# A change to a kernel

A Trainium2 kernel in Tile for eight cores. Each change is traced through the code before it is run; then its result is given, and at the end why.

## The inputs

From the reference program:

~~~python
kernel_name = 'mk_adaln_d1_jaxref_r8_888ff4'
~~~

The reference program's inputs, by name, type and shape, before any split over the cores:

~~~text
L0_attn_x: bfloat16 [1, 2048, 256]
L0_attn_rms_w: bfloat16 [256]
L0_attn_wq: bfloat16 [256, 256]
L0_attn_wk: bfloat16 [256, 64]
L0_attn_wv: bfloat16 [256, 64]
L0_attn_wo: bfloat16 [256, 256]
L0_ffn_gate_weight: bfloat16 [16, 256]
L0_ffn_e_score_correction_bias: bfloat16 [16]
L0_ffn_gate_w: bfloat16 [16, 128, 256]
L0_ffn_up_w: bfloat16 [16, 128, 256]
L0_ffn_down_w: bfloat16 [16, 256, 128]
L0_ffn_sh_gate_w: bfloat16 [256, 256]
L0_ffn_sh_up_w: bfloat16 [256, 256]
L0_ffn_sh_down_w: bfloat16 [256, 256]
L0_c: bfloat16 [1, 256]
L0_wmod: bfloat16 [256, 1536]
~~~

## The kernel

This version passes the check below.

~~~python
import ml_dtypes
import numpy as np
import concourse.bass as bass
from concourse import mybir
A = mybir.AluOpType
F = mybir.ActivationFunctionType
X = mybir.AxisListType.X
BF = mybir.dt.bfloat16
F32 = mybir.dt.float32
HF = mybir.dt.float16
AX8 = ("core_a", "core_b", "hbm")
NEG = -1e30
def input_shard_spec():
    return {
        "L0_ffn_gate_w": (AX8, None, None),
        "L0_ffn_up_w": (AX8, None, None),
        "L0_ffn_down_w": (AX8, None, None),
        "L0_ffn_sh_gate_w": (AX8, None),
        "L0_ffn_sh_up_w": (AX8, None),
        "L0_ffn_sh_down_w": (AX8, None),
    }
def _tables():
    d = np.arange(16)
    inv = 1.0 / 10000.0 ** (np.arange(0, 16, 2) / 16.0)
    sgn = np.where(d % 2 == 0, -1.0, 1.0)
    rope = np.zeros((8, 128, 896), np.float32)
    mask = np.zeros((8, 128, 288 + 512), np.float32)
    i = np.arange(32)[:, None]
    for c in range(8):
        pos = 256 * c - 64 + np.arange(320)
        ang = np.maximum(pos, 0)[None, :] * inv[d // 2][:, None]
        cos, sin = np.cos(ang), np.sin(ang) * sgn[:, None]
        q = np.concatenate([0.25 * cos[:, 64:], -0.25 * sin[:, 64:]], 0)
        rope[c, :, 0:256] = np.tile(q, (4, 1))
        rope[c, :, 256:576] = np.tile(cos, (8, 1))
        rope[c, :, 576:896] = np.tile(np.concatenate([sin, -sin], 0), (4, 1))
        jj = np.arange(96)[None, :]
        for v in range(3):
            ok = (jj >= i) & (jj <= i + 64)
            if c == 0 and v < 2:
                ok = ok & (jj >= 64 - 32 * v)
            mask[c, :, 96 * v : 96 * v + 96] = np.tile(np.where(ok, 0.0, NEG), (4, 1))
        j = np.arange(128)[None, :]
        for v in range(2):
            for t in range(2):
                qi = 32 * t + i
                ok = (j >= qi) & (j <= qi + 64)
                if c == 0 and v == 0:
                    ok = ok & (j >= 64)
                o = 288 + (v * 2 + t) * 128
                mask[c, :, o : o + 128] = np.tile(np.where(ok, 0.0, NEG), (4, 1))
    ident = np.eye(128, dtype=np.float32)
    onehot = np.tile(np.eye(32, dtype=np.float32), (4, 4))
    const = np.concatenate([ident, onehot], 1)
    b = ml_dtypes.bfloat16
    return rope.astype(np.float16), mask.astype(b), const.astype(b)
def kernel(tc, ins, outs):
    nc = tc.nc
    S, V, G, T, SP = nc.scalar, nc.vector, nc.gpsimd, nc.tensor, nc.sync
    x_d = ins["L0_attn_x"][0]
    out = outs[0]
    rope_np, mask_np, const_np = _tables()
    rope_d = nc.inline_tensor(rope_np, name="rope_t")
    mask_d = nc.inline_tensor(mask_np, name="mask_t")
    const_d = nc.inline_tensor(const_np, name="const_t")
    with (
        tc.sbuf_pool(name="sb", bufs=1) as sb,
        tc.sbuf_pool(name="wk", bufs=3) as wk,
        tc.psum_pool(name="ps", bufs=8) as ps,
        tc.tile_pool(name="dr", bufs=1, space=bass.MemoryType.DRAM) as dr,
    ):
        def bank(name, dt=F32):
            return ps.tile([128, 512 if dt == F32 else 1024], dt, name=name, tag="bk")
        def sbt(shape, dt, name):
            return sb.tile(shape, dt, name=name)
        warm = sbt([128, 512], BF, "warm")
        G.memset(warm[:], 0.0)
        epsln = sbt([128, 2], F32, "epsln")
        G.memset(epsln[:, 0:1], 1e-5)
        G.memset(epsln[:, 1:2], 1e-6)
        mhalf = sbt([128, 1], F32, "mhalf")
        G.memset(mhalf[:], -0.5)
        onesm = sbt([128, 128], BF, "onesm")
        G.memset(onesm[:], 1.0 / 256.0)
        xh = sbt([128, 256], BF, "xh")
        G.memset(xh[64:128, :], 0.0)
        gs8 = sbt([128, 2, 8], F32, "gs8")
        G.memset(gs8[:], NEG)
        vaug = sbt([128, 4, 4, 17], HF, "vaug")
        G.memset(vaug[:], 1.0)
        S.preload_act_table_set("natural_log_exp_and_others")
        pid = SP.partition_id()
        xt = sbt([128, 2, 256], BF, "xt")
        const = sbt([128, 256], BF, "const")
        crt = sbt([128, 2], BF, "crt")
        rmt = sbt([128, 2], BF, "rmt")
        gwn = sbt([32, 128], BF, "gwn")
        wmod = sbt([128, 2, 1536], BF, "wmod")
        wm_d = ins["L0_wmod"].rearrange("(c p) n -> p c n", p=128)
        natg = sbt([128, 2, 256], BF, "natg")
        natu = sbt([128, 2, 256], BF, "natu")
        natd = sbt([128, 2, 2, 128], BF, "natd")
        nats = sbt([96, 256], BF, "nats")
        wq = sbt([128, 2, 256], BF, "wq")
        wkb = sbt([128, 2, 64], BF, "wkb")
        wvb = sbt([128, 2, 64], BF, "wvb")
        wo = sbt([128, 2, 256], BF, "wo")
        rope = sbt([128, 896], HF, "rope")
        mask = sbt([128, 800], BF, "mask")
        biasb = sbt([128, 16], BF, "biasb")
        S.dma_start(out=wmod[:, :, 0:512], in_=wm_d[:, :, 0:512])
        S.dma_start(out=crt[:], in_=ins["L0_c"].rearrange("o (c p) -> p (o c)", p=128))
        S.dma_start(out=const[:], in_=const_d[:])
        SP.dma_start(out=xt[:], in_=x_d[bass.ds(pid * 256, 256), :].rearrange("(t p) f -> p t f", p=128))
        SP.dma_start(out=xh[0:64, :], in_=x_d[bass.ds(((pid + 7) % 8) * 256 + 192, 64), :])
        SP.dma_start(out=rmt[:], in_=ins["L0_attn_rms_w"].rearrange("(c p) -> p c", p=128))
        SP.dma_start(out=wkb[:], in_=ins["L0_attn_wk"].rearrange("(c p) n -> p c n", p=128))
        SP.dma_start(out=wq[:], in_=ins["L0_attn_wq"].rearrange("(c p) n -> p c n", p=128))
        SP.dma_start(out=rope[:], in_=rope_d[bass.ds(pid, 1)].rearrange("o p w -> (o p) w"))
        SP.dma_start(out=wvb[:], in_=ins["L0_attn_wv"].rearrange("(c p) n -> p c n", p=128))
        SP.dma_start(out=natg[:], in_=ins["L0_ffn_gate_w"].rearrange("n f h -> f n h"))
        SP.dma_start(out=natu[:], in_=ins["L0_ffn_up_w"].rearrange("n f h -> f n h"))
        SP.dma_start(out=wmod[:, :, 512:1536], in_=wm_d[:, :, 512:1536])
        SP.dma_start(out=mask[:], in_=mask_d[bass.ds(pid, 1)].rearrange("o p w -> (o p) w"))
        SP.dma_start(out=nats[0:32, :], in_=ins["L0_ffn_sh_gate_w"][:])
        SP.dma_start(out=nats[32:64, :], in_=ins["L0_ffn_sh_up_w"][:])
        SP.dma_start(out=nats[64:96, :], in_=ins["L0_ffn_sh_down_w"][:])
        SP.dma_start(out=natd[:], in_=ins["L0_ffn_down_w"].rearrange("n (c p) f -> p n c f", p=128))
        SP.dma_start(out=wo[:], in_=ins["L0_attn_wo"].rearrange("(c p) n -> p c n", p=128))
        SP.dma_start(out=gwn[:], in_=ins["L0_ffn_gate_weight"].rearrange("n (c p) -> (n c) p", p=128))
        SP.dma_start(
            out=biasb[:], in_=ins["L0_ffn_e_score_correction_bias"][:].partition_broadcast(128)
        )
        ident = const[:, 0:128]
        idh = sbt([128, 128], HF, "idh")
        onehot = const[:, 128:256]
        wpkA = sbt([128, 1216], BF, "wpkA")
        wpkB = sbt([128, 512], BF, "wpkB")
        wallA = sbt([128, 8, 1216], BF, "wallA")
        wallB = sbt([128, 8, 512], BF, "wallB")
        fin = [sbt([128, 256], BF, f"fin{t}") for t in range(2)]
        every = [sbt([128, 8, 256], BF, f"every{t}") for t in range(2)]
        with tc.collective(
            replica_groups=[list(range(8))],
            shared_outs=[wallA[:], wallB[:], every[0][:], every[1][:]],
            sems=4,
        ) as cc, tc.manual_schedule(
            engines={mybir.EngineType.PE, mybir.EngineType.Activation, mybir.EngineType.DVE, mybir.EngineType.Pool}
        ):
            wps = bank("wps")
            def spin(k, n=256):
                for _ in range(k):
                    T.matmul(wps[:, 0:n], lhsT=warm[:, 0:128], rhs=warm[:, 0:n], start=True, stop=True)
            spin(11)
            ec = sbt([128, 2], F32, "ec")
            cs = sbt([128, 2], HF, "cs")
            S.activation(out=ec[:], in_=crt[:], func=F.Exp, scale=-1.0)
            S.activation(out=ec[:], in_=ec[:], func=F.Ln, bias=1.0)
            S.activation(out=ec[:], in_=ec[:], func=F.Exp, scale=-1.0)
            for c in range(2):
                S.mul(cs[:, c : c + 1], crt[:, c : c + 1], ec[:, c : c + 1])
            modp = bank("modp")
            for k, j in enumerate((0, 1, 2, 3)):
                for c in range(2):
                    T.matmul(modp[:, k : k + 1], lhsT=wmod[:, c, j * 128 : j * 128 + 128], rhs=cs[:, c : c + 1], start=c == 0, stop=c == 1)
            spin(6)
            st = sbt([128, 3, 6], F32, "st")
            mv = sbt([128, 3, 2], F32, "mv")
            for k, src in enumerate((xt[:, 0, :], xt[:, 1, :], xh[:])):
                V.bn_stats(out=st[:, k, :], in_=src)
            for k in range(3):
                V.bn_aggr(out=mv[:, k, :], in_=st[:, k, :])
            rstd = sbt([128, 3], F32, "rstd")
            S.activation(out=rstd[:], in_=mv[:, :, 1], func=F.Ln, bias=epsln[:, 0:1])
            S.activation(out=rstd[:], in_=rstd[:], func=F.Exp, scale=-0.5)
            xc = sbt([128, 3, 256], HF, "xc")
            dg = sbt([128, 3, 128], HF, "dg")
            for k, src in enumerate((xt[:, 0, :], xt[:, 1, :], xh[:])):
                V.tensor_scalar(out=xc[:, k, :], in0=src, scalar1=mv[:, k, 0:1], scalar2=None, op0=A.subtract)
            moda = sbt([128, 2, 2], F32, "moda")
            modr = sbt([128, 2, 2], F32, "modr")
            V.tensor_copy(out=moda[:, 0, :], in_=modp[:, 0:2])
            V.tensor_scalar(out=moda[:, 1, :], in0=modp[:, 2:4], scalar1=1.0, scalar2=None, op0=A.add)
            V.tensor_tensor(out=modr[:], in0=moda[:], in1=rmt[:].unsqueeze(1).broadcast_to([128, 2, 2]), op=A.mult)
            for k in range(3):
                V.tensor_scalar(out=dg[:, k, :], in0=ident, scalar1=rstd[:, k : k + 1], scalar2=None, op0=A.mult)
            wqA = sbt([128, 4, 2, 4, 2, 16], HF, "wqA")
            wkA = sbt([128, 2, 2, 4, 2, 16], HF, "wkA")
            wks = wkb[:].rearrange("p c (g d) -> p (c g) d", g=4)
            wkd = wkA[:].rearrange("p a c g u d -> p a u (c g) d")
            for a in range(2):
                G.tensor_copy(out=wkd[:, a, a], in_=wks)
                for e in range(2):
                    G.tensor_copy(out=wkd[:, a, 1 - a, :, e::2], in_=wks[:, :, 1 - e :: 2])
            wqs = wq[:].rearrange("p c (g r d) -> p r (c g) d", g=4, r=4)
            wqd = wqA[:].rearrange("p r c g s d -> p s r (c g) d")
            G.tensor_copy(out=wqd[:, 0], in_=wqs)
            V.tensor_copy(out=wqd[:, 1], in_=wqs)
            G.tensor_copy(out=idh[:], in_=ident)
            biasp = sbt([128, 16], F32, "biasp")
            G.tensor_scalar(out=biasp[:], in0=biasb[:], scalar1=0.5, scalar2=None, op0=A.add)
            zT = [bank(f"zT{c}") for c in range(2)]
            for c in range(2):
                cc_ = slice(c * 128, c * 128 + 128)
                T.matmul(zT[c][:, 64:192], lhsT=xc[:, 0, cc_], rhs=dg[:, 0, :], start=True, stop=True)
                T.matmul(zT[c][:, 192:320], lhsT=xc[:, 1, cc_], rhs=dg[:, 1, :], start=True, stop=True)
                T.matmul(zT[c][:, 0:64], lhsT=xc[0:64, 2, cc_], rhs=dg[0:64, 2, 0:64], start=True, stop=True)
            pw0 = bank("pw0", BF)
            for n in range(2):
                for c in range(2):
                    T.transpose(pw0[:, (n * 2 + c) * 128 : (n * 2 + c + 1) * 128], natg[:, n, c * 128 : c * 128 + 128], ident)
            for n in range(2):
                for c in range(2):
                    o = 512 + (n * 2 + c) * 128
                    T.transpose(pw0[:, o : o + 128], natu[:, n, c * 128 : c * 128 + 128], ident)
            hT = sbt([128, 2, 320], HF, "hT")
            sq = sbt([128, 2, 320], BF, "sq")
            for c in range(2):
                S.activation(out=sq[:, c, :], in_=zT[c][:, 0:320], func=F.Square, scale=moda[:, 1, c : c + 1], bias=moda[:, 0, c : c + 1])
                V.tensor_scalar(out=hT[:, 1 - c, :], in0=zT[1 - c][:, 0:320], scalar1=modr[:, 1, 1 - c : 2 - c], scalar2=modr[:, 0, 1 - c : 2 - c], op0=A.mult, op1=A.add)
            kps = [bank("kA"), bank("kB")]
            qps = [bank("q0"), bank("q1")]
            msp = bank("msp")
            def kmm(s, c):
                T.matmul(kps[s][:, 0:320], lhsT=wkA[:, s, c].rearrange("p g u d -> p (g u d)"), rhs=hT[:, c, :], start=c == 1, stop=c == 0)
            def qmm(r):
                for c in range(2):
                    T.matmul(qps[r // 2][:, (r % 2) * 256 : (r % 2) * 256 + 256], lhsT=wqA[:, r, c].rearrange("p g s d -> p (g s d)"), rhs=hT[:, c, 64:320], start=c == 0, stop=c == 1)
            kmm(0, 1)
            kmm(1, 1)
            kmm(0, 0)
            kmm(1, 0)
            for c in range(2):
                T.matmul(msp[:, 0:320], lhsT=onesm[:], rhs=sq[:, c, :], start=c == 0, stop=c == 1)
            qmm(2)
            qmm(3)
            modq = bank("modq")
            for k in range(8):
                for c in range(2):
                    T.matmul(modq[:, k : k + 1], lhsT=wmod[:, c, (4 + k) * 128 : (5 + k) * 128], rhs=cs[:, c : c + 1], start=c == 0, stop=c == 1)
            qmm(0)
            qmm(1)
            vps = bank("vp")
            for b in range(4):
                for c in range(2):
                    T.matmul(vps[:, 256 + b : 257 + b], lhsT=sq[:, c, 64 * b : 64 * b + 128], rhs=onesm[:, 0:1], start=c == 0, stop=c == 1)
            for b in range(4):
                for c in range(2):
                    T.matmul(vps[:, b * 64 : b * 64 + 64], lhsT=hT[:, c, 64 * b : 64 * b + 128], rhs=wvb[:, c, :], start=c == 0, stop=c == 1)
            lnms = sbt([128, 320], F32, "lnms")
            rs2 = sbt([128, 320], HF, "rs2")
            S.copy(out=wpkA[:, 0:512], in_=pw0[:, 0:512])
            S.activation(out=lnms[:], in_=msp[:, 0:320], func=F.Ln, bias=epsln[:, 1:2])
            S.activation(out=rs2[:], in_=lnms[:], func=F.Exp, scale=-0.5)
            S.copy(out=wpkA[:, 512:1024], in_=pw0[:, 512:1024])
            q1s = sbt([128, 512], HF, "q1s")
            S.copy(out=q1s[:], in_=qps[1][:])
            modb = sbt([128, 8], F32, "modb")
            S.copy(out=modb[:], in_=modq[:, 0:8])
            rs2c = sbt([128, 4], F32, "rs2c")
            S.activation(out=rs2c[:], in_=vps[:, 256:260], func=F.Ln, bias=epsln[:, 1:2])
            S.activation(out=rs2c[:], in_=rs2c[:], func=F.Exp, scale=-0.5)
            k1 = sbt([128, 320], HF, "k1")
            k2 = sbt([128, 320], HF, "k2")
            khat = sbt([128, 320], HF, "khat")
            V.tensor_tensor(out=k1[:], in0=kps[0][:, 0:320], in1=rope[:, 256:576], op=A.mult)
            V.tensor_tensor(out=k2[:], in0=kps[1][:, 0:320], in1=rope[:, 576:896], op=A.mult)
            V.tensor_tensor(out=k1[:], in0=k1[:], in1=k2[:], op=A.add)
            qtab = sbt([128, 256], HF, "qtab")
            V.tensor_tensor(out=qtab[:], in0=rope[:, 0:256], in1=rs2[:, 64:320], op=A.mult)
            V.tensor_tensor(out=khat[:], in0=k1[:], in1=rs2[:], op=A.mult)
            qhat = sbt([128, 8, 4, 32], HF, "qhat")
            for h, srcq in ((0, qps[0]), (1, q1s)):
                V.tensor_tensor(
                    out=qhat[:, :, 2 * h : 2 * h + 2, :].rearrange("p c r q -> p r c q"),
                    in0=srcq[:].rearrange("p (r c q) -> p r c q", r=2, c=8),
                    in1=qtab[:].rearrange("p (c q) -> p c q", c=8).unsqueeze(1).broadcast_to([128, 2, 8, 32]),
                    op=A.mult,
                )
            V.tensor_tensor(
                out=vaug[:, :, :, 0:16], in0=vps[:, 0:256].rearrange("p (b g d) -> p b g d", b=4, g=4),
                in1=rs2c[:].unsqueeze(2).unsqueeze(3).broadcast_to([128, 4, 4, 16]), op=A.mult,
            )
            modc = modb[:].rearrange("p (a b) -> p a b", a=4)[:, 0::3]
            cbp = sbt([128, 2], F32, "cbp")
            gs = sbt([128, 2, 2], F32, "gs")
            gm = sbt([128, 2, 2], F32, "gm")
            gcol = sbt([128, 2, 2], F32, "gcol")
            gch = sbt([128, 2, 2], HF, "gch")
            G.tensor_scalar(out=gs[:], in0=modc, scalar1=0.0, scalar2=0.5, op0=A.is_ge, op1=A.subtract)
            G.tensor_scalar(out=gm[:], in0=modc, scalar1=-1.0, scalar2=0.25, op0=A.mult, op1=A.max)
            V.tensor_tensor(out=gm[:], in0=gm[:], in1=modc, op=A.max)
            V.scalar_tensor_tensor(out=gcol[:], in0=gm[:], scalar=2.0, in1=gs[:], op0=A.mult, op1=A.mult)
            G.tensor_copy(out=gch[:], in_=gcol[:])
            natdg = sbt([128, 2, 2, 128], BF, "natdg")
            for c in range(2):
                G.tensor_scalar(out=natdg[:, :, c, :], in0=natd[:, :, c, :], scalar1=gcol[:, 1, c : c + 1], scalar2=None, op0=A.mult)
            G.tensor_scalar(out=cbp[:], in0=modb[:, 4:6], scalar1=1.0, scalar2=None, op0=A.add)
            pws = bank("pws", BF)
            for c in range(2):
                T.transpose(pws[:, c * 96 : c * 96 + 96], nats[0:96, c * 128 : c * 128 + 128], const[0:96, 0:96])
            T.transpose(pws[:, 256:288], gwn[:], const[0:32, 0:32])
            S.copy(out=wpkA[:, 1024:1216], in_=pws[:, 0:192])
            gwT = sbt([128, 2, 16], BF, "gwT")
            S.copy(out=gwT[:], in_=pws[:, 256:288].rearrange("p (n c) -> p c n", c=2))
            wincA = cc.remote_dma_broadcast_einops(wallA[:], wpkA[:], remote_sem=cc.sems[0], repeat="R p f -> S p R f")
            gbc = sbt([128, 256], F32, "gbc")
            woG = sbt([128, 2, 256], HF, "woG")
            wincB = []
            gabp = []
            def gate_rows():
                gab = bank("gab")
                for k in range(4):
                    T.matmul(gab[:, k * 128 : k * 128 + 128], lhsT=gch[:, k // 2, k % 2 : k % 2 + 1].broadcast_to([128, 128]), rhs=idh[:], start=True, stop=True)
                V.tensor_tensor(out=woG[:], in0=wo[:], in1=gab[:, 0:256].unsqueeze(1).broadcast_to([128, 2, 256]), op=A.mult)
                gabp.append(gab)
            def pack_down():
                pw1 = bank("pw1", BF)
                for n in range(2):
                    for c in range(2):
                        o = (n * 2 + c) * 128
                        T.transpose(pw1[:, o : o + 128], natdg[:, n, c, :], ident)
                S.copy(out=wpkB[:], in_=pw1[:, 0:512])
                wincB.append(cc.remote_dma_broadcast_einops(wallB[:], wpkB[:], remote_sem=cc.sems[3], repeat="R p f -> S p R f"))
            negm = sbt([128, 8, 4], BF, "negm")
            mb = {}
            def max_mm(t, gg):
                mb.update({g: bank(f"mx{t}{g}") for g in gg})
                for ci in range(4):
                    c32 = 4 * t + ci
                    v = min(c32, 2)
                    for g in gg:
                        rows = slice(32 * g, 32 * g + 32)
                        T.matmul(
                            mb[g][:, ci * 96 : ci * 96 + 96],
                            lhsT=qhat[rows, c32].rearrange("p r q -> p (r q)"),
                            rhs=khat[rows, 32 * c32 : 32 * c32 + 96],
                            start=ci == 0, stop=False, skip_group_check=True, tile_position=(32 * g, 0),
                        )
                    for g in gg:
                        rows = slice(32 * g, 32 * g + 32)
                        T.matmul(
                            mb[g][:, ci * 96 : ci * 96 + 96],
                            lhsT=onehot[rows, :], rhs=mask[rows, 96 * v : 96 * v + 96],
                            start=False, stop=True, skip_group_check=True, tile_position=(32 * g, 0),
                        )
            def max_red(t, *gg):
                for g in gg:
                    V.tensor_reduce(out=negm[:, 4 * t : 4 * t + 4, g], in_=mb[g][:, 0:384].rearrange("p (c k) -> p c k", c=4), axis=X, op=A.max, negate=True)
            sp = {}
            def score_t(t, gg):
                for g in gg:
                    sp[t, g] = bank(f"sc{t}{g}")
                for cj in range(2):
                    c64 = 2 * t + cj
                    for g in gg:
                        rows = slice(32 * g, 32 * g + 32)
                        T.matmul(
                            sp[t, g][:, cj * 256 : cj * 256 + 256],
                            lhsT=khat[rows, 64 * c64 : 64 * c64 + 128],
                            rhs=qhat[rows, 2 * c64 : 2 * c64 + 2].rearrange("p u r q -> p r u q"),
                            start=cj == 0, stop=False, skip_group_check=True, tile_position=(32 * g, 0),
                        )
                    for u in range(2):
                        o = 288 + (min(c64, 1) * 2 + u) * 128
                        for g in gg:
                            rows = slice(32 * g, 32 * g + 32)
                            T.matmul(
                                sp[t, g][:, cj * 256 : cj * 256 + 256].rearrange("p (r u q) -> p u r q", u=2, q=32)[:, u],
                                lhsT=mask[rows, o : o + 128], rhs=onehot[rows, :],
                                start=False, stop=False, skip_group_check=True, tile_position=(32 * g, 0),
                            )
            pts = {}
            def sub_exp(t, g):
                for cj in range(2):
                    for u in range(2):
                        c32 = 4 * t + 2 * cj + u
                        T.matmul(
                            sp[t, g][:, cj * 256 : cj * 256 + 256].rearrange("p (r u q) -> p u r q", u=2, q=32)[:, u],
                            lhsT=negm[:, c32, g : g + 1].broadcast_to([128, 128]), rhs=ident,
                            start=False, stop=True, skip_group_check=True,
                        )
                pts[t, g] = wk.tile([128, 2, 4, 64], HF, name=f"pt{g}", bufs=2)
                S.activation(out=pts[t, g][:].rearrange("p c r q -> p (c r q)"), in_=sp[t, g][:], func=F.Exp)
            x2 = {}
            pvb = {}
            def pv(t, *gg):
                if t not in pvb:
                    pvb[t] = bank(f"pv{t}")
                for g in gg:
                    for r in range(4):
                        for cj in range(2):
                            T.matmul(
                                pvb[t][64 * cj : 64 * cj + 64, (g * 4 + r) * 17 : (g * 4 + r) * 17 + 17],
                                lhsT=pts[t, g][:, cj, r, :], rhs=vaug[:, 2 * t + cj, g, :],
                                start=True, stop=True, skip_group_check=True, tile_position=(0, 64 * cj),
                            )
            def pv_norm(t):
                pvv = pvb[t][:, 0:272].rearrange("p (h d) -> p h d", d=17)
                rden = wk.tile([128, 16], F32, name="rden", bufs=2)
                V.reciprocal(out=rden[:], in_=pvv[:, :, 16])
                at = wk.tile([128, 16, 16], HF, name="at", bufs=2)
                V.tensor_tensor(out=at[:], in0=pvv[:, :, 0:16], in1=rden[:].unsqueeze(2).broadcast_to([128, 16, 16]), op=A.mult)
                return at
            def attn_tr(t, at):
                atf = at[:].rearrange("p h d -> p (h d)")
                atp = bank(f"atp{t}", HF)
                for c in range(2):
                    T.transpose(atp[:, c * 128 : c * 128 + 128], atf[:, c * 128 : c * 128 + 128], idh[:])
                return atp
            def attn_cp(atp):
                aT = wk.tile([128, 2, 128], HF, name="aT", bufs=2)
                V.tensor_copy(out=aT[:].rearrange("p c q -> p (c q)"), in_=atp[:, 0:256])
                return aT
            def attn_out(t, aT):
                op = x2[t] = bank(f"x2_{t}")
                T.matmul(op[:, 0:256], lhsT=ident, rhs=xt[:, t, :], start=True, stop=False, skip_group_check=True)
                for c in range(2):
                    T.matmul(op[:, 0:256], lhsT=aT[:, c, :], rhs=woG[:, c, :], start=False, stop=c == 1, skip_group_check=True)
            h2T = [sbt([128, 2, 128], HF, f"h2T{t}") for t in range(2)]
            def ln2_a(t):
                xx = x2[t][:, 0:256]
                st2 = wk.tile([128, 6], F32, name="st2", bufs=2)
                mv2 = wk.tile([128, 2], F32, name="mv2", bufs=2)
                V.bn_stats(out=st2[:], in_=xx)
                V.bn_aggr(out=mv2[:], in_=st2[:])
                r2 = wk.tile([128, 1], F32, name="r2", bufs=2)
                G.tensor_scalar(out=r2[:], in0=mv2[:, 1:2], scalar1=1e-5, scalar2=None, op0=A.add)
                G.tensor_tensor(out=r2[:], in0=r2[:], in1=mhalf[:], op=A.pow)
                return mv2, r2
            def ln2_c(t, mv2):
                x2c = wk.tile([128, 256], HF, name="x2c", bufs=2)
                V.tensor_scalar(out=x2c[:], in0=x2[t][:, 0:256], scalar1=mv2[:, 0:1], scalar2=None, op0=A.subtract)
                return x2c
            def ln2_d(t, x2c, r2):
                dg2 = wk.tile([128, 128], HF, name="dg2", bufs=2)
                V.tensor_scalar(out=dg2[:], in0=ident, scalar1=r2[:], scalar2=None, op0=A.mult)
                z2p = [bank(f"z2p{t}{c}") for c in range(2)]
                for c in range(2):
                    T.matmul(z2p[c][:, 0:128], lhsT=x2c[:, c * 128 : c * 128 + 128], rhs=dg2[:], start=True, stop=True)
                return z2p
            def ln2_h(t, z2p):
                V.tensor_scalar(out=h2T[t][:, 0, :], in0=z2p[0][:, 0:128], scalar1=cbp[:, 0:1], scalar2=modb[:, 2:3], op0=A.mult, op1=A.add)
                if t == 0:
                    S.activation(out=h2T[t][:, 1, :], in_=z2p[1][:, 0:128], func=F.Identity, scale=cbp[:, 1:2], bias=modb[:, 3:4])
                else:
                    V.tensor_scalar(out=h2T[t][:, 1, :], in0=z2p[1][:, 0:128], scalar1=cbp[:, 1:2], scalar2=modb[:, 3:4], op0=A.mult, op1=A.add)
            wbs = sbt([128, 2, 16, 128], BF, "wbs")
            lgp = {}
            def logits(t):
                lgp[t] = bank(f"lgp{t}")
                for c in range(2):
                    T.matmul(lgp[t][:, 0:16], lhsT=h2T[t][:, c, :], rhs=gwT[:, c, :], start=c == 0, stop=c == 1)
            def router(t):
                def f(n, name):
                    return sbt([128, n], F32, f"{name}{t}")
                th, sc, sfc, mx, sm, g1, g2 = f(16, "th"), f(16, "sc"), f(16, "sfc"), f(8, "mx"), f(8, "sm"), f(4, "g1"), f(4, "g2")
                top, pen, msk, t4, sel, den = f(8, "top"), f(4, "pen"), f(16, "msk"), f(8, "t4"), f(16, "sel"), f(1, "den")
                wgt = sbt([128, 16], BF, f"wgt{t}")
                S.activation(out=th[:], in_=lgp[t][:, 0:16], func=F.Tanh, scale=0.5)
                G.tensor_scalar(out=sc[:], in0=th[:], scalar1=0.5, scalar2=0.5, op0=A.mult, op1=A.add)
                pr = sfc[:].rearrange("p (g a e) -> p (g a) e", g=4, a=2)
                mxv = mx[:].rearrange("p (g a) -> p g a", a=2)
                smv = sm[:].rearrange("p (g a) -> p g a", a=2)
                g4 = gs8[:, t, 0:4]
                return wgt, [
                    lambda: V.scalar_tensor_tensor(out=sfc[:], in0=th[:], scalar=0.5, in1=biasp[:], op0=A.mult, op1=A.add),
                    lambda: V.tensor_tensor(out=mx[:], in0=pr[:, :, 0], in1=pr[:, :, 1], op=A.max),
                    lambda: V.tensor_tensor(out=sm[:], in0=pr[:, :, 0], in1=pr[:, :, 1], op=A.add),
                    lambda: V.tensor_tensor(out=g1[:], in0=mxv[:, :, 0], in1=mxv[:, :, 1], op=A.add),
                    lambda: V.tensor_tensor(out=g2[:], in0=smv[:, :, 0], in1=smv[:, :, 1], op=A.max),
                    lambda: V.tensor_tensor(out=g4, in0=g1[:], in1=g2[:], op=A.max),
                    lambda: V.max(out=top[:], in_=gs8[:, t, :]),
                    lambda: V.tensor_scalar(out=pen[:], in0=g4, scalar1=top[:, 1:2], scalar2=NEG, op0=A.is_lt, op1=A.mult),
                    lambda: V.tensor_tensor(
                        out=msk[:].rearrange("p (g e) -> p g e", g=4), in0=sfc[:].rearrange("p (g e) -> p g e", g=4),
                        in1=pen[:].unsqueeze(2).broadcast_to([128, 4, 4]), op=A.add,
                    ),
                    lambda: V.max(out=t4[:], in_=msk[:]),
                    lambda: V.scalar_tensor_tensor(out=sel[:], in0=msk[:], scalar=t4[:, 3:4], in1=sc[:], op0=A.is_ge, op1=A.mult, accum_out=den[:]),
                    lambda: V.tensor_scalar(out=den[:], in0=den[:], scalar1=1e-20, scalar2=None, op0=A.add),
                    lambda: V.reciprocal(out=den[:], in_=den[:]),
                    lambda: V.tensor_scalar(out=wgt[:], in0=sel[:], scalar1=den[:], scalar2=2.5, op0=A.mult, op1=A.mult),
                ]
            wscr = [dr.tile([16, 128], BF, name=f"wscr{t}") for t in range(2)]
            def w_out(t, wgt):
                wtp = bank(f"wtp{t}", BF)
                T.transpose(wtp[0:16, 0:128], wgt[:], ident)
                wT = sbt([16, 128], BF, f"wT{t}")
                V.tensor_copy(out=wT[:], in_=wtp[0:16, 0:128])
                SP.dma_start(out=wscr[t][:], in_=wT[:])
                SP.dma_start(
                    out=wbs[:, t].rearrange("p n k -> p (n k)"),
                    in_=wscr[t][:].rearrange("n k -> (n k)").partition_broadcast(128),
                )
            shw = sbt([128, 2, 2, 256], BF, "shw")
            dsh = sbt([128, 2, 256], BF, "dsh")
            NP = 9
            ON_POOL = {(0, 1), (0, 2), (0, 3), (0, 4), (0, 6), (1, 2), (1, 5)}
            def wslice(p, kind, e, c):
                if p == 0:
                    return shw[:, kind, c, 128 * e : 128 * e + 128]
                o = kind * 512 + (e * 2 + c) * 128
                return wallA[:, p - 1, o : o + 128]
            def dslice(p, e):
                if p == 0:
                    return dsh[:, e, :]
                return wallB[:, p - 1, e * 256 : e * 256 + 256]
            act = [sbt([128, NP, 256], BF, f"act{t}") for t in range(2)]
            acw = [sbt([128, NP, 256], BF, f"acw{t}") for t in range(2)]
            gu = {}
            def gate_up(t, p):
                bk = gu[t, p] = bank(f"gu{t}{p}")
                for kind in range(2):
                    for e in range(2):
                        o = (2 * kind + e) * 128
                        for c in range(2):
                            T.matmul(bk[:, o : o + 128], lhsT=wslice(p, kind, e, c), rhs=h2T[t][:, c, :], start=c == 0, stop=c == 1)
            def glu(t, p):
                s_ = wk.tile([128, 256], BF, name="s_", bufs=4)
                S.activation(out=s_[:], in_=gu[t, p][:, 0:256], func=F.Silu)
                if (t, p) in ON_POOL:
                    u_ = wk.tile([128, 256], BF, name="u_")
                    S.copy(out=u_[:], in_=gu[t, p][:, 256:512])
                    G.tensor_tensor(out=act[t][:, p, :], in0=u_[:], in1=s_[:], op=A.mult)
                else:
                    V.tensor_tensor(out=act[t][:, p, :], in0=gu[t, p][:, 256:512], in1=s_[:], op=A.mult)
            def weigh(t, p):
                V.tensor_tensor(out=acw[t][:, p, :].rearrange("p (e k) -> p e k", e=2), in0=act[t][:, p, :].rearrange("p (e k) -> p e k", e=2), in1=wbs[:, t, 2 * p - 2 : 2 * p, :], op=A.mult)
            def down(t, p):
                a = act[t] if p == 0 else acw[t]
                for e in range(2):
                    T.matmul(x2[t][:, 0:256], lhsT=a[:, p, e * 128 : e * 128 + 128], rhs=dslice(p, e), start=False, stop=e == 1, skip_group_check=True)
            incs = []
            def send(t):
                S.copy(out=fin[t][:], in_=x2[t][:, 0:256])
                incs.append(cc.remote_dma_broadcast_einops(every[t][:], fin[t][:], remote_sem=cc.sems[1 + t], repeat="R p f -> S p R f"))
            junk = []
            def keep(k):
                if not junk:
                    junk.append(bank("junk"))
                for _ in range(k):
                    T.matmul(junk[0][:, 0:128], lhsT=warm[:, 0:128], rhs=warm[:, 0:128], start=True, stop=True)
            R4 = range(4)
            max_mm(0, R4)
            max_red(0, *R4)
            score_t(0, R4)
            gate_rows()
            for g in R4:
                sub_exp(0, g)
            S.copy(out=gbc[:], in_=gabp[0][:, 256:512])
            max_mm(1, R4)
            pv(0, *R4)
            max_red(1, 0, 1)
            at0 = pv_norm(0)
            score_t(1, R4)
            sub_exp(1, 0)
            max_red(1, 2)
            atp0 = attn_tr(0, at0)
            aT0 = attn_cp(atp0)
            sub_exp(1, 1)
            max_red(1, 3)
            attn_out(0, aT0)
            sub_exp(1, 2)
            mv_0, r_0 = ln2_a(0)
            x2c0 = ln2_c(0, mv_0)
            sub_exp(1, 3)
            pv(1, 0, 1, 2)
            z2p0 = ln2_d(0, x2c0, r_0)
            pv(1, 3)
            ln2_h(0, z2p0)
            S.preload_act_table_set("silu_and_others")
            cc.wait_inc(cc.sems[0], wincA, acquire=[wallA[:]])
            U = [(t, p) for t in range(2) for p in (1, 2, 3, 0, 4, 5, 6, 7, 8)]
            todo = U[:]
            def more(k=1):
                for _ in range(k):
                    if todo:
                        gate_up(*todo.pop(0))
            logits(0)
            more(2)
            w0, R0 = router(0)
            def run(R, k):
                for _ in range(k):
                    if R:
                        R.pop(0)()
            at1 = pv_norm(1)
            run(R0, 1)
            atp1 = attn_tr(1, at1)
            run(R0, 2)
            glu(*U[0])
            aT1 = attn_cp(atp1)
            attn_out(1, aT1)
            run(R0, 2)
            for c in range(2):
                G.tensor_copy(
                    out=shw[:, :, c, :].rearrange("p k (r f) -> p k r f", r=8),
                    in_=wallA[:, :, 1024 + c * 96 : 1024 + c * 96 + 64].rearrange("p r (k f) -> p k r f", k=2),
                )
            more()
            run(R0, 1)
            mv_1, r_1 = ln2_a(1)
            glu(*U[1])
            run(R0, 1)
            x2c1 = ln2_c(1, mv_1)
            more()
            z2p1 = ln2_d(1, x2c1, r_1)
            run(R0, 2)
            ln2_h(1, z2p1)
            glu(*U[2])
            run(R0, 14)
            more()
            w_out(0, w0)
            logits(1)
            w1, R1 = router(1)
            glu(*U[3])
            more()
            pack_down()
            for e in range(2):
                G.tensor_tensor(
                    out=dsh[:, e, :].rearrange("p (r f) -> p r f", r=8), in0=wallA[:, :, 1024 + e * 96 + 64 : 1024 + e * 96 + 96],
                    in1=gbc[:].rearrange("p (r f) -> p r f", r=8), op=A.mult,
                )
            cc.wait_inc(cc.sems[3], wincB[0], acquire=[wallB[:]])
            for k in range(4, len(U)):
                run(R1, 3)
                glu(*U[k])
                more()
                if R1 is not None and not R1:
                    R1 = None
                    w_out(1, w1)
                if k == 11:
                    down(0, 0)
                if k == 14:
                    down(1, 0)
            for t in range(2):
                for p in range(1, NP):
                    weigh(t, p)
                    down(t, p)
                send(t)
            for t in range(2):
                cc.wait_inc(cc.sems[1 + t], incs[t], acquire=[every[t][:]])
        for t in range(2):
            SP.dma_start(out=out[0].rearrange("(r t p) f -> t p r f", r=8, t=2)[t], in_=every[t][:])
~~~

## The check

Each version is built for the chip and then run in the instruction-level simulator with its race detector on. The run must end, and the outputs must be finite and agree with the reference within bounds. A version can fail by a data race, a semaphore race, a deadlock, NaN or inf, wrong values, a read of memory that it has not written, or a refusal by the build. The simulator fills memory that was never written with NaN and refuses most reads of bytes that still belong to an earlier tile. Tile gives a tile its slot at its first write; tiles of one tag take their slots in the order in which the code first writes them, while other ready work may be reordered; a deadlock over slots is found when the kernel is built.

## Change 1, to the kernel above

~~~diff
--- before.py
+++ after.py
@@ -418,15 +418,19 @@
                 for c in range(2):
                     T.matmul(op[:, 0:256], lhsT=aT[:, c, :], rhs=woG[:, c, :], start=False, stop=c == 1, skip_group_check=True)
             h2T = [sbt([128, 2, 128], HF, f"h2T{t}") for t in range(2)]
-            def ln2_a(t):
+            def ln2_a(t, pool):
                 xx = x2[t][:, 0:256]
                 st2 = wk.tile([128, 6], F32, name="st2", bufs=2)
                 mv2 = wk.tile([128, 2], F32, name="mv2", bufs=2)
                 V.bn_stats(out=st2[:], in_=xx)
                 V.bn_aggr(out=mv2[:], in_=st2[:])
                 r2 = wk.tile([128, 1], F32, name="r2", bufs=2)
-                G.tensor_scalar(out=r2[:], in0=mv2[:, 1:2], scalar1=1e-5, scalar2=None, op0=A.add)
-                G.tensor_tensor(out=r2[:], in0=r2[:], in1=mhalf[:], op=A.pow)
+                if pool:
+                    V.tensor_scalar(out=r2[:], in0=mv2[:, 1:2], scalar1=1e-5, scalar2=None, op0=A.add)
+                    G.tensor_tensor(out=r2[:], in0=r2[:], in1=mhalf[:], op=A.pow)
+                else:
+                    S.activation(out=r2[:], in_=mv2[:, 1:2], func=F.Ln, bias=epsln[:, 0:1])
+                    S.activation(out=r2[:], in_=r2[:], func=F.Exp, scale=-0.5)
                 return mv2, r2
             def ln2_c(t, mv2):
                 x2c = wk.tile([128, 256], HF, name="x2c", bufs=2)
@@ -435,16 +439,13 @@
             def ln2_d(t, x2c, r2):
                 dg2 = wk.tile([128, 128], HF, name="dg2", bufs=2)
                 V.tensor_scalar(out=dg2[:], in0=ident, scalar1=r2[:], scalar2=None, op0=A.mult)
-                z2p = [bank(f"z2p{t}{c}") for c in range(2)]
-                for c in range(2):
-                    T.matmul(z2p[c][:, 0:128], lhsT=x2c[:, c * 128 : c * 128 + 128], rhs=dg2[:], start=True, stop=True)
+                z2p = bank(f"z2p{t}")
+                for c in range(2):
+                    T.matmul(z2p[:, c * 128 : c * 128 + 128], lhsT=x2c[:, c * 128 : c * 128 + 128], rhs=dg2[:], start=True, stop=True)
                 return z2p
             def ln2_h(t, z2p):
-                V.tensor_scalar(out=h2T[t][:, 0, :], in0=z2p[0][:, 0:128], scalar1=cbp[:, 0:1], scalar2=modb[:, 2:3], op0=A.mult, op1=A.add)
-                if t == 0:
-                    S.activation(out=h2T[t][:, 1, :], in_=z2p[1][:, 0:128], func=F.Identity, scale=cbp[:, 1:2], bias=modb[:, 3:4])
-                else:
-                    V.tensor_scalar(out=h2T[t][:, 1, :], in0=z2p[1][:, 0:128], scalar1=cbp[:, 1:2], scalar2=modb[:, 3:4], op0=A.mult, op1=A.add)
+                for c in range(2):
+                    V.tensor_scalar(out=h2T[t][:, c, :], in0=z2p[:, c * 128 : c * 128 + 128], scalar1=cbp[:, c : c + 1], scalar2=modb[:, 2 + c : 3 + c], op0=A.mult, op1=A.add)
             wbs = sbt([128, 2, 16, 128], BF, "wbs")
             lgp = {}
             def logits(t):
@@ -496,7 +497,7 @@
             shw = sbt([128, 2, 2, 256], BF, "shw")
             dsh = sbt([128, 2, 256], BF, "dsh")
             NP = 9
-            ON_POOL = {(0, 1), (0, 2), (0, 3), (0, 4), (0, 6), (1, 2), (1, 5)}
+            ON_POOL = {(0, 1), (0, 2), (0, 3), (0, 6), (1, 2), (1, 5)}
             def wslice(p, kind, e, c):
                 if p == 0:
                     return shw[:, kind, c, 128 * e : 128 * e + 128]
@@ -545,9 +546,10 @@
             max_mm(0, R4)
             max_red(0, *R4)
             score_t(0, R4)
-            gate_rows()
             for g in R4:
                 sub_exp(0, g)
+                if g == 1:
+                    gate_rows()
             S.copy(out=gbc[:], in_=gabp[0][:, 256:512])
             max_mm(1, R4)
             pv(0, *R4)
@@ -555,66 +557,64 @@
             at0 = pv_norm(0)
             score_t(1, R4)
             sub_exp(1, 0)
-            max_red(1, 2)
             atp0 = attn_tr(0, at0)
             aT0 = attn_cp(atp0)
+            max_red(1, 2)
             sub_exp(1, 1)
+            attn_out(0, aT0)
+            mv_0, r_0 = ln2_a(0, False)
+            x2c0 = ln2_c(0, mv_0)
             max_red(1, 3)
-            attn_out(0, aT0)
             sub_exp(1, 2)
-            mv_0, r_0 = ln2_a(0)
-            x2c0 = ln2_c(0, mv_0)
             sub_exp(1, 3)
+            S.preload_act_table_set("silu_and_others")
             pv(1, 0, 1, 2)
             z2p0 = ln2_d(0, x2c0, r_0)
             pv(1, 3)
             ln2_h(0, z2p0)
-            S.preload_act_table_set("silu_and_others")
             cc.wait_inc(cc.sems[0], wincA, acquire=[wallA[:]])
-            U = [(t, p) for t in range(2) for p in (1, 2, 3, 0, 4, 5, 6, 7, 8)]
+            U = [(t, p) for t in range(2) for p in (1, 2, 3, 4, 5, 6, 7, 8, 0)]
             todo = U[:]
             def more(k=1):
                 for _ in range(k):
                     if todo:
                         gate_up(*todo.pop(0))
-            logits(0)
-            more(2)
-            w0, R0 = router(0)
             def run(R, k):
                 for _ in range(k):
                     if R:
                         R.pop(0)()
             at1 = pv_norm(1)
+            logits(0)
+            more(1)
+            w0, R0 = router(0)
+            atp1 = attn_tr(1, at1)
+            aT1 = attn_cp(atp1)
+            more(1)
+            glu(*U[0])
+            attn_out(1, aT1)
+            run(R0, 3)
+            mv_1, r_1 = ln2_a(1, True)
             run(R0, 1)
-            atp1 = attn_tr(1, at1)
-            run(R0, 2)
-            glu(*U[0])
-            aT1 = attn_cp(atp1)
-            attn_out(1, aT1)
-            run(R0, 2)
+            x2c1 = ln2_c(1, mv_1)
+            more(1)
+            run(R0, 3)
+            glu(*U[1])
+            more(1)
+            z2p1 = ln2_d(1, x2c1, r_1)
+            ln2_h(1, z2p1)
+            more(1)
+            glu(*U[2])
+            logits(1)
+            run(R0, 14)
+            w_out(0, w0)
+            w1, R1 = router(1)
             for c in range(2):
                 G.tensor_copy(
                     out=shw[:, :, c, :].rearrange("p k (r f) -> p k r f", r=8),
                     in_=wallA[:, :, 1024 + c * 96 : 1024 + c * 96 + 64].rearrange("p r (k f) -> p k r f", k=2),
                 )
             more()
-            run(R0, 1)
-            mv_1, r_1 = ln2_a(1)
-            glu(*U[1])
-            run(R0, 1)
-            x2c1 = ln2_c(1, mv_1)
-            more()
-            z2p1 = ln2_d(1, x2c1, r_1)
-            run(R0, 2)
-            ln2_h(1, z2p1)
-            glu(*U[2])
-            run(R0, 14)
-            more()
-            w_out(0, w0)
-            logits(1)
-            w1, R1 = router(1)
             glu(*U[3])
-            more()
             pack_down()
             for e in range(2):
                 G.tensor_tensor(
~~~

### Trace

1. The hunks, in order.
 - `ln2_a(t, pool)`: `r2` is now V add + G pow, or ACT Ln and Exp.
 - `ln2_d`: the two z2p banks become one bank `z2p{t}`, columns 0:128 and 128:256, tag `bk`.
 - `ln2_h`: both halves on V.
 - `ON_POOL` loses (0, 4).
 - `gate_rows()` moves between `sub_exp(0, 1)` and `sub_exp(0, 2)`.
 - `max_red(1, 2)` and `max_red(1, 3)` move later, `attn_out(0)` and `ln2_a(0)` earlier, and the silu table preload moves before `pv(1, ...)`.
 - `U` takes p in the order (1, 2, 3, 4, 5, 6, 7, 8, 0).
 - `pv_norm(1)`, `logits`, `more`, `glu`, `router(1)` and the `shw` copies are reordered. A `more()` after `glu(*U[3])` goes away.

2. `r2` for t=0. `S.activation(out=r2[:], in_=mv2[:, 1:2], func=F.Ln, bias=epsln[:, 0:1])` uses a [128,1] fp32 SBUF bias, and column 0 holds 1e-5 from a memset. Exp with scale -0.5 then gives (var+eps)^-0.5. Which table is active? `natural_log_exp_and_others` holds both functions, as the Trainium skill's "ScalarE: Activation LUTs" states, and the silu preload comes only after `sub_exp(1, 3)`. For t=1, V writes `r2` and G raises it to `mhalf`; all of this is in SBUF, so Pool is legal. This closes.

3. Single z2p bank. Does the second `start=True` destroy the first group? Each half is one matmul with start and stop. The second clears bits over the bank, and by the Trainium skill's "PSUM — Partial Sum Buffer" page only the bits are cleared, not the data. Columns 0:128 keep their values, and nothing accumulates there later. `ln2_h` reads [128,128] slices with `cbp[:, c]` and `modb[:, 2 + c]`: the same columns as before. It closes.

4. Attention order and slots, 8 in `bk`. A deadlock needs a first write whose slot is freed only by a later instruction.
 - At `gate_rows`: mx00..03 are released by `max_red(0)`. sc00 and sc01 have their Exp written already. sc02, sc03 and gab are live, so there is room.
 - `max_mm(1)`: gab (its last read, the `gbc` copy, is already written) and the sc0 banks are all released by earlier lines. 4 are live.
 - `pv(0)`: 5 live. After `max_red(1, 0, 1)` and `pv_norm(0)`, `score_t(1)` leaves mx12, mx13 and sc10..13: 6.
 - `atp0`: sc10 is read by `sub_exp(1, 0)`, so at most 6 are live.
 - `x2_0`: mx13, sc12, sc13, x2_0: 4.
 
 `sub_exp(1, 2)` needs `negm` g=2, written by `max_red(1, 2)` earlier; `sub_exp(1, 3)` follows `max_red(1, 3)`. `attn_out(0)` needs `woG` and `aT0`, both earlier. No wait points forward.

5. Second half, slots again. `lgp0` and gu01 give 3 live with x2_0. `atp1`: x2_0, gu01, atp1. gu02, then `glu(0, 1)`, then x2_1. gu03, gu04 and z2p1 make 5 with the two x2 banks. Then gu05, lgp1 and wtp0 reach 6. gu06 and pw1 reach at most 5. No cycle appears.

6. Count of `gate_up` calls before the final loop. The `more` calls are 1, 1, 1, 1, 1 and 1 (after the `shw` copies), so U[0] to U[5]. In the loop, trip k runs `glu(*U[k])` and then `more()`. At k=4 six are issued, and at trip k, before its `more`, k+2 are issued, so every `gu` exists before its glu. The removed `more()` is balanced by the extra earlier ones: the total before the loop was 2+1+1+1+1 = 6 before too.

7. `shw` with the new order. `gate_up(0, 0)` is U[8], issued at k=6; `shw` is written on Pool before the loop. U[0..5] are p=1..6 and read only `wallA`, acquired by the `sems[0]` wait. Closed.

8. Router lists. `run(R0, 3)`, 1, 3, then 14 exhausts the 14 entries before `w_out(0, w0)`. `router(1)` follows `logits(1)`, which follows `ln2_h(1)`. R1 at 3 per trip from k=4 empties at k=8, and `w_out(1, w1)` runs there. Ordered.

9. Who writes `act[t][:, 0, :]` before `down(t, 0)`? The loop tail is not in the diff: `if k == 11: down(0, 0)` and `if k == 14: down(1, 0)`. The only writer of `act[1][:, 0, :]` is `glu(1, 0)`. By hand:
 - Old U: (1, 0) is index 9+3 = 12, so `glu(1, 0)` ran at k=12, before k=14.
 - New U for t=0: indices 0..8 are p = 1..8, 0. `glu(0, 0)` runs at k=8, before `down(0, 0)` at k=11. This one is safe.
 - New U for t=1: index 9 is (1, 1), 14 is (1, 6), 16 is (1, 8), 17 is (1, 0). `glu(1, 0)` runs at k=17, the last trip.
 
 At k=14, `down(1, 0)` issues `T.matmul(x2[1][:, 0:256], lhsT=a[:, 0, e * 128 : e * 128 + 128], rhs=dslice(0, e), ...)` with a = `act[1]`, three trips before those bytes are produced.

10. Could something else fill or order those bytes? `act[1]` is `sbt([128, NP, 256], BF, "act1")`, one slot in pool `sb`, with no memset. Glus 9..14 write slices p=1..6 only, so the tile has its slot but slice p=0 is unwritten. Dependencies follow the traced order: the matmul is traced before the write, so it becomes a read that the later write must wait for, and nothing makes the read wait. PE is under `manual_schedule`, so its order stays as written. The read is certain on every schedule. The memory still carries the never-written fill, so NaN would also reach x2_1, `fin1` and the output if the run went on.

11. The remaining change, (0, 4) leaving `ON_POOL`, makes V multiply one PSUM operand with the SBUF `s_`; one PSUM input is legal on VectorE.

12. Weighing. Slots, table set, z2p bank and router order all close. The one fault is step 9: `down(1, 0)` at k=14 reads `act[1][:, 0, :]`, which `glu(1, 0)` writes only at k=17. It is certain and not schedule dependent. The forecast is a read of unwritten memory, with NaN in the output as its downstream form.

Verdict before the run: it reads memory that it has not written, or goes out of bounds (chance of passing: 3 in 100).

### Result

The version read memory that it had not written, or went out of bounds.

~~~text
concourse.bass_interp.WorkerFailure: Worker process crashed during simulation: 1 (exit code 1), 2 (exit code 1), 3 (exit code 1), 4 (exit code 1), 5 (exit code 1), 6 (exit code 1), 7 (exit code 1), 8 (exit code 1)
Worker 1 raised RuntimeError: Attempt to read data for sbuf tensor act1_381 (id: 79) accessed memory that's uninitialized
(The other workers' errors are in this exception's `raised`, and on stderr.)
~~~

## Trying a fix

Step 9 found this fault. The message's `act1_381` is `act[1]`, whose p=0 slice `down(1, 0)` reads at k=14 before `glu(1, 0)` writes it at k=17. The repair must put the read after that write; moving its trip keeps the new `U`.

~~~diff
--- before.py
+++ after.py
@@ -632,5 +632,5 @@
                 if k == 11:
                     down(0, 0)
-                if k == 14:
+                if k == 17:
                     down(1, 0)
             for t in range(2):
~~~

In trip 17 `glu(*U[k])` writes the p=0 slice of `act[1]`, then `down(1, 0)` reads it, still before the `weigh` and `down` loop and before `send(1)`. The accumulation into `x2[1]` keeps the same terms, and its bank stays live anyway, so the bank count does not grow. `down(0, 0)` at k=11 already follows k=8. The remaining risk is a fault in the reordered router that the first stop hid; it looks small. Chance of passing: 93 in 100.

The patched version passed the check.

The run confirms that reading the p=0 slice of `act[1]` after trip 17's glu passes; the patched version was not run on a chip. The patch cures the fault and adds no order beyond what is needed. It gives up only the early place of `down(1, 0)`, which PE now meets three trips later. Moving `(1, 0)` to an index from 9 to 14 in `U` would also order the read after its write, but changes the new order. An index below 5 would not do, because `gate_up(1, 0)` would then read `shw` before the Pool copies write it.

## Why change 1 failed

The deciding rule comes from the code's order: a read traced before the write of its bytes gets no wait for that write, and nothing else writes that slice. In the passing kernel `(1, 0)` sat at index 9+3 = 12, so its glu preceded the call at k=14.

On a chip (not run) the matmul would add products of leftover SBUF bytes into `x2[1]`, giving wrong results.

The trace in hindsight. The forecast was right, and step 9 decided it; step 10's "slices p=1..6 only" recounts correctly for indices 9 to 14.

Step 6 has a slip at the end of the loop: "at trip k, before its `more`, k+2 are issued" holds for k=4 to 16 only. `U` has 18 entries, all issued by the end of trip 15, so at k=17 the count is 18 and not 19. Its conclusion stands, since every `gu` still exists before its glu.

The patched version leaves the rest of the change in place. Its pass settles the doubts on `r2`, the shared z2p bank and router order as far as the simulator goes.

To carry over. When a change reorders a list that a loop walks by index, recompute every hard-coded trip number in that loop, such as `if k == 14`, against the new index of the entry whose output it consumes.
